# Full raw-Bass kernel for a latent-attention block with rope, followed by a gated ternary feed-forward block, each with layer norm and residual

A Trainium2 kernel in raw Bass, reviewed for correctness before it was run.

## The reference

~~~python
import numpy as np
import jax
import jax.numpy as jnp
def _softmax(x, axis=-1):
    return jax.nn.softmax(x, axis=axis)
def _gelu(x):
    return jax.nn.gelu(x, approximate=True)
def _silu(x):
    return jax.nn.silu(x)
def _sigmoid(x):
    return jax.nn.sigmoid(x)
def _layernorm(x, axis=-1, eps=1e-05):
    m = jnp.mean(x, axis=axis, keepdims=True)
    v = jnp.var(x, axis=axis, keepdims=True)
    return (x - m) / jnp.sqrt(v + eps)
def _scatter_add(tgt, idx, src, axis=0):
    return tgt.at[idx].add(src)
def _segment_sum(src, seg, n):
    return jax.ops.segment_sum(src, seg, n)
kernel_name = 'mk_sandwich_d1_jaxref_r8_5b6e8d'
def setup_inputs(seed: int=0):
    np.random.seed(seed)
    _w = jnp.asarray
    def _L0_attn_setup():
        import jax, jax.numpy as jnp
        import numpy as np
        D_MODEL, N_HEADS = (128, 16)
        D_H = D_MODEL // N_HEADS
        D_HR = D_H // 2
        D_LATENT = 32
        THETA = 10000.0
        def rope(x, theta=THETA):
            S, d = (x.shape[-2], x.shape[-1])
            inv = theta ** (-jnp.arange(0, d, 2, dtype=jnp.float32) / d)
            ang = jnp.arange(S, dtype=jnp.float32)[:, None] * inv
            cos, sin = (jnp.cos(ang), jnp.sin(ang))
            x1, x2 = (x[..., 0::2], x[..., 1::2])
            r1 = x1 * cos - x2 * sin
            r2 = x1 * sin + x2 * cos
            return jnp.stack([r1, r2], axis=-1).reshape(x.shape)
        key = jax.random.key(seed)
        ks = jax.random.split(key, 9)
        s = lambda fan_in: 1.0 / np.sqrt(fan_in)
        return {'x': jax.random.normal(ks[0], (4, 256, D_MODEL), jnp.float32), 'W_DQ': jax.random.normal(ks[1], (D_MODEL, D_LATENT), jnp.float32) * s(D_MODEL), 'W_UQ': jax.random.normal(ks[2], (D_LATENT, N_HEADS * D_H), jnp.float32) * s(D_LATENT), 'W_QR': jax.random.normal(ks[3], (D_LATENT, N_HEADS * D_HR), jnp.float32) * s(D_LATENT), 'W_DKV': jax.random.normal(ks[4], (D_MODEL, D_LATENT), jnp.float32) * s(D_MODEL), 'W_UK': jax.random.normal(ks[5], (D_LATENT, N_HEADS * D_H), jnp.float32) * s(D_LATENT), 'W_UV': jax.random.normal(ks[6], (D_LATENT, N_HEADS * D_H), jnp.float32) * s(D_LATENT), 'W_KR': jax.random.normal(ks[7], (D_MODEL, D_HR), jnp.float32) * s(D_MODEL), 'W_O': jax.random.normal(ks[8], (N_HEADS * D_H, D_MODEL), jnp.float32) * s(N_HEADS * D_H)}
    _L0_attn_in = _L0_attn_setup()
    def _L0_ffn_setup():
        import jax, jax.numpy as jnp
        import numpy as np
        D_IN, D_HID = (128, 512)
        def _ternary(key, shape):
            return jax.random.randint(key, shape, -1, 2).astype(jnp.float32)
        def _tlin(x, w, s):
            return jnp.einsum('bsi,oi->bso', x, w) * s
        key = jax.random.key(seed)
        ks = jax.random.split(key, 12)
        inv = lambda fan: 1.0 / np.sqrt(fan).astype(np.float32)
        return {'x': jax.random.normal(ks[0], (4, 256, D_IN), dtype=jnp.float32), 'w1_w': _ternary(ks[1], (D_HID, D_IN)), 'w1_s': jax.random.uniform(ks[2], (D_HID,), dtype=jnp.float32) * inv(D_IN), 'w2_w': _ternary(ks[3], (D_HID, D_IN)), 'w2_s': jax.random.uniform(ks[4], (D_HID,), dtype=jnp.float32) * inv(D_IN), 'h1_w': _ternary(ks[5], (D_HID, D_HID)), 'h1_s': jax.random.uniform(ks[6], (D_HID,), dtype=jnp.float32) * inv(D_HID), 'h2_w': _ternary(ks[7], (D_HID, D_HID)), 'h2_s': jax.random.uniform(ks[8], (D_HID,), dtype=jnp.float32) * inv(D_HID), 'w3_w': _ternary(ks[9], (D_IN, D_HID)), 'w3_s': jax.random.uniform(ks[10], (D_IN,), dtype=jnp.float32) * inv(D_HID)}
    _L0_ffn_in = _L0_ffn_setup()
    _d = {'L0_attn_x': _L0_attn_in['x'], 'L0_attn_W_DQ': _L0_attn_in['W_DQ'], 'L0_attn_W_UQ': _L0_attn_in['W_UQ'], 'L0_attn_W_QR': _L0_attn_in['W_QR'], 'L0_attn_W_DKV': _L0_attn_in['W_DKV'], 'L0_attn_W_UK': _L0_attn_in['W_UK'], 'L0_attn_W_UV': _L0_attn_in['W_UV'], 'L0_attn_W_KR': _L0_attn_in['W_KR'], 'L0_attn_W_O': _L0_attn_in['W_O'], 'L0_ffn_w1_w': _L0_ffn_in['w1_w'], 'L0_ffn_w1_s': _L0_ffn_in['w1_s'], 'L0_ffn_w2_w': _L0_ffn_in['w2_w'], 'L0_ffn_w2_s': _L0_ffn_in['w2_s'], 'L0_ffn_h1_w': _L0_ffn_in['h1_w'], 'L0_ffn_h1_s': _L0_ffn_in['h1_s'], 'L0_ffn_h2_w': _L0_ffn_in['h2_w'], 'L0_ffn_h2_s': _L0_ffn_in['h2_s'], 'L0_ffn_w3_w': _L0_ffn_in['w3_w'], 'L0_ffn_w3_s': _L0_ffn_in['w3_s']}
    _x0 = _d['L0_attn_x']
    _d['L0_attn_x'] = jax.random.normal(jax.random.fold_in(jax.random.key(seed), 1), (1, 2048, 128), dtype=_x0.dtype)
    del _x0
    return _d
def reference(L0_attn_x, L0_attn_W_DQ, L0_attn_W_UQ, L0_attn_W_QR, L0_attn_W_DKV, L0_attn_W_UK, L0_attn_W_UV, L0_attn_W_KR, L0_attn_W_O, L0_ffn_w1_w, L0_ffn_w1_s, L0_ffn_w2_w, L0_ffn_w2_s, L0_ffn_h1_w, L0_ffn_h1_s, L0_ffn_h2_w, L0_ffn_h2_s, L0_ffn_w3_w, L0_ffn_w3_s):
    def _L0_attn_ref(x, W_DQ, W_UQ, W_QR, W_DKV, W_UK, W_UV, W_KR, W_O):
        import jax, jax.numpy as jnp
        import numpy as np
        D_MODEL, N_HEADS = (128, 16)
        D_H = D_MODEL // N_HEADS
        D_HR = D_H // 2
        D_LATENT = 32
        THETA = 10000.0
        def rope(x, theta=THETA):
            S, d = (x.shape[-2], x.shape[-1])
            inv = theta ** (-jnp.arange(0, d, 2, dtype=jnp.float32) / d)
            ang = jnp.arange(S, dtype=jnp.float32)[:, None] * inv
            cos, sin = (jnp.cos(ang), jnp.sin(ang))
            x1, x2 = (x[..., 0::2], x[..., 1::2])
            r1 = x1 * cos - x2 * sin
            r2 = x1 * sin + x2 * cos
            return jnp.stack([r1, r2], axis=-1).reshape(x.shape)
        B, S, _ = x.shape
        d_qk = D_H + D_HR
        c_q = x @ W_DQ
        Qc = (c_q @ W_UQ).reshape(B, S, N_HEADS, D_H).transpose(0, 2, 1, 3)
        Qr = (c_q @ W_QR).reshape(B, S, N_HEADS, D_HR).transpose(0, 2, 1, 3)
        Qr = rope(Qr)
        c_kv = x @ W_DKV
        Kc = (c_kv @ W_UK).reshape(B, S, N_HEADS, D_H).transpose(0, 2, 1, 3)
        Kr = rope((x @ W_KR)[:, None, :, :])
        Kr = jnp.broadcast_to(Kr, (B, N_HEADS, S, D_HR))
        V = (c_kv @ W_UV).reshape(B, S, N_HEADS, D_H).transpose(0, 2, 1, 3)
        Q = jnp.concatenate([Qc, Qr], axis=-1)
        K = jnp.concatenate([Kc, Kr], axis=-1)
        scores = jnp.einsum('bhqd,bhkd->bhqk', Q, K)
        scores = jnp.clip(scores, -80.0, 80.0)
        causal = jnp.tril(jnp.ones((S, S), dtype=bool))
        scores = jnp.where(causal, scores, -jnp.inf)
        weights = jax.nn.softmax(scores / jnp.sqrt(jnp.float32(d_qk)), axis=-1)
        attn = jnp.einsum('bhqk,bhkd->bhqd', weights, V)
        attn = attn.transpose(0, 2, 1, 3).reshape(B, S, N_HEADS * D_H)
        return attn @ W_O
    def _L0_ffn_ref(x, w1_w, w1_s, w2_w, w2_s, h1_w, h1_s, h2_w, h2_s, w3_w, w3_s):
        import jax, jax.numpy as jnp
        import numpy as np
        D_IN, D_HID = (128, 512)
        def _ternary(key, shape):
            return jax.random.randint(key, shape, -1, 2).astype(jnp.float32)
        def _tlin(x, w, s):
            return jnp.einsum('bsi,oi->bso', x, w) * s
        h = jax.nn.silu(_tlin(x, w1_w, w1_s)) * _tlin(x, w2_w, w2_s)
        h = jax.nn.gelu(_tlin(h, h1_w, h1_s), approximate=False)
        h = jax.nn.gelu(_tlin(h, h2_w, h2_s), approximate=False)
        return _tlin(h, w3_w, w3_s)
    x = L0_attn_x
    x = x + _layernorm(_L0_attn_ref(_layernorm(x, axis=-1), L0_attn_W_DQ, L0_attn_W_UQ, L0_attn_W_QR, L0_attn_W_DKV, L0_attn_W_UK, L0_attn_W_UV, L0_attn_W_KR, L0_attn_W_O), axis=-1)
    x = x + _layernorm(_L0_ffn_ref(_layernorm(x, axis=-1), L0_ffn_w1_w, L0_ffn_w1_s, L0_ffn_w2_w, L0_ffn_w2_s, L0_ffn_h1_w, L0_ffn_h1_s, L0_ffn_h2_w, L0_ffn_h2_s, L0_ffn_w3_w, L0_ffn_w3_s), axis=-1)
    return x
_drawn_inputs = setup_inputs
def setup_inputs(seed=0):
    import zlib
    import numpy as np
    out = dict(_drawn_inputs(seed))
    spreads = {}
    factors = {}
    for name, (base, spread) in spreads.items():
        noise = np.random.default_rng([zlib.crc32(name.encode()), seed]).standard_normal(out[name].shape)
        drawn = base * np.exp(spread * noise) if base else spread * noise
        out[name] = jnp.asarray(drawn.astype(out[name].dtype))
    for name, factor in factors.items():
        out[name] = (out[name] * factor).astype(out[name].dtype)
    return out
~~~

## The kernel

A first version; none has passed the check yet.

The kernel computes the whole layer in one program on five hand-synchronised engines. Up projections and feed-forward products run as float32r matmuls over high and low halves. Scores run as one bf16 matmul over all nine products of three-way splits of Q and K, staged through DRAM. Attention skips the softmax maximum: it exponentiates, clips the exponentials, masks the diagonal block, and takes the denominator from a ones column beside V. SBUF is reused between the projection, attention and feed-forward phases by closing allocation stacks early.

~~~python
from contextlib import ExitStack
import numpy as np
import concourse.bass as bass
from concourse import mybir
F32 = mybir.dt.float32
F32R = mybir.dt.float32r
BF16 = mybir.dt.bfloat16
ALU = mybir.AluOpType
ACT = mybir.ActivationFunctionType
S = 2048
D = 128
H, DH, DR = 16, 8, 4
DQK = DH + DR
LAT = 32
HID = 512
MB = HID // 128
TILE = 512
NT = S // TILE
NB = TILE // 128
KB = S // 128
NQ = H // 4
PARTS = 3
ROWS = PARTS * PARTS * DQK
VW = DH + 1
EPS = 1e-5
SCALE = 1.0 / float(np.sqrt(np.float32(DQK)))
HI = float(np.exp(80.0 * SCALE))
LO = float(np.exp(-80.0 * SCALE))
PBUF = 4
SLOTS = 3
def steps():
    return [(t, kb, max(0, kb - NB * t) * 128) for t in range(NT) for kb in range(NB * (t + 1))]
STEPS = steps()
NSTEP = len(STEPS)
LAST = [NB * (t + 1) * (t + 2) // 2 for t in range(NT)]
def build(nc, x, wdown, wup, table, ident, mask, wo, w12, h12, w3, scales, out):
    with ExitStack() as ctx:
        def sb(name, shape, dt=F32, stack=ctx):
            return stack.enter_context(nc.sbuf_tensor(name, shape, dt))
        def sem(name):
            return ctx.enter_context(nc.semaphore(name))
        x_sb = sb("x_sb", [128, KB, D])
        attn = sb("attn", [128, KB, D])
        id_sb = sb("id_sb", [128, 128])
        wo_sb = sb("wo_sb", [128, D])
        sc_sb = sb("sc_sb", [128, 4 * MB + 1])
        w12h = sb("w12h", [128, 2, HID], F32R)
        w12l = sb("w12l", [128, 2, HID], F32R)
        h12h = sb("h12h", [128, 2, MB, HID], F32R)
        h12l = sb("h12l", [128, 2, MB, HID], F32R)
        w3h = sb("w3h", [128, MB, D], F32R)
        w3l = sb("w3l", [128, MB, D], F32R)
        stat = sb("stat", [128, NB, 6])
        mv = sb("mv", [128, NB, 2])
        var_eps = sb("var_eps", [128, NB])
        rstd = sb("rstd", [128, NB])
        neg_half = sb("neg_half", [128, NB])
        att = ExitStack()
        w_raw = sb("w_raw", [128, 2 * MB * HID], stack=att)
        v_all = sb("v_all", [128, KB, NQ, 4 * VW], stack=att)
        v_quad = sb("v_quad", [128, KB, 4, VW], stack=att)
        k_st = sb("k_st", [ROWS, 4, S], BF16, stack=att)
        q_st = sb("q_st", [ROWS, 4, S], BF16, stack=att)
        zeros = sb("zeros", [128, TILE], stack=att)
        msk = sb("msk", [128, 128], stack=att)
        acc_sb = sb("acc_sb", [128, TILE], stack=att)
        rcp = sb("rcp", [128, NB, 4], stack=att)
        proj = ExitStack()
        xn = sb("xn", [128, NB, D], stack=proj)
        xnT = sb("xnT", [128, TILE], stack=proj)
        wd_sb = sb("wd_sb", [128, 3 * 128], stack=proj)
        up_raw = sb("up_raw", [128, 512], stack=proj)
        up_sb = sb("up_sb", [128, 512], F32R, stack=proj)
        tab = sb("tab", [128, S], stack=proj)
        c_sb = [sb(f"c{i}_sb", [128, TILE], F32R, stack=proj) for i in range(2)]
        parts = [sb(f"part{i}", [128 if i < 2 else 64, PARTS, TILE], BF16, stack=proj) for i in range(4)]
        resid = [sb(f"resid{i}", [128 if i < 2 else 64, TILE], stack=proj) for i in range(4)]
        rope = [[sb(f"rope{i}{j}", [64, TILE], stack=proj) for j in range(3)] for i in range(2)]
        proj.close()
        p_sb = sb("p_sb", [128, PBUF, 4, TILE], stack=att)
        att.close()
        ffn = ExitStack()
        x1 = sb("x1", [128, KB, D], stack=ffn)
        xb = sb("xb", [128, NB, D], stack=ffn)
        nb = sb("nb", [128, NB], stack=ffn)
        attnT = sb("attnT", [128, TILE], stack=ffn)
        xn2 = sb("xn2", [128, NB, D], stack=ffn)
        xTh = sb("xTh", [128, S], F32R, stack=ffn)
        xTl = sb("xTl", [128, S], F32R, stack=ffn)
        g_h = [[sb(f"g{i}{j}h", [128, MB, TILE], F32R, stack=ffn) for j in range(2)] for i in range(2)]
        g_l = [[sb(f"g{i}{j}l", [128, MB, TILE], F32R, stack=ffn) for j in range(2)] for i in range(2)]
        g_f = [sb(f"gf{i}", [128, TILE], stack=ffn) for i in range(3)]
        s_f = [sb(f"sf{i}", [128, TILE], stack=ffn) for i in range(2)]
        u_f = sb("u_f", [128, TILE], stack=ffn)
        y_sb = sb("y_sb", [128, TILE], stack=ffn)
        o_sb = sb("o_sb", [128, NB, D], stack=ffn)
        ffn.close()
        ps = ctx.enter_context(nc.psum_tensor("ps", [128, 8, TILE], F32))
        B_TR, B_C, B_KR, B_QC, B_QR, B_KC, B_V = 0, 1, 3, 4, 5, 6, 7
        B_ACC = 6
        q_dram = nc.dram_tensor("q_parts", [H, PARTS, DQK, S], BF16).ap()
        k_dram = nc.dram_tensor("k_parts", [H, DQK, PARTS, S], BF16).ap()
        x_in = [sem(f"x_in{t}") for t in range(NT)]
        consts_in = sem("consts_in")
        ffnw_in = sem("ffnw_in")
        up_split = sem("up_split")
        ffnw_split = sem("ffnw_split")
        ones_set = sem("ones_set")
        ln_step = sem("ln_step")
        var_ready = sem("var_ready")
        stats_seen = sem("stats_seen")
        rstd_ready = sem("rstd_ready")
        xn_ready = sem("xn_ready")
        tr_done = sem("tr_done")
        xnT_ready = sem("xnT_ready")
        down_done = sem("down_done")
        c_hi = sem("c_hi")
        c_lo = sem("c_lo")
        up_done = sem("up_done")
        v_copied = sem("v_copied")
        rope_mul = sem("rope_mul")
        rope_done = sem("rope_done")
        part0 = sem("part0")
        resid0 = sem("resid0")
        part1 = sem("part1")
        part2 = sem("part2")
        parts_out = sem("parts_out")
        k_in = [sem(f"k_in{t}") for t in range(NT)]
        q_in = [sem(f"q_in{t}") for t in range(NT)]
        v_in = sem("v_in")
        scores_done = sem("scores_done")
        exp_done = sem("exp_done")
        clip_done = sem("clip_done")
        pv_done = sem("pv_done")
        acc_zero = sem("acc_zero")
        acc_out = sem("acc_out")
        accT_done = sem("accT_done")
        rcp_done = sem("rcp_done")
        attn_done = sem("attn_done")
        att_end = sem("att_end")
        at_done = sem("at_done")
        attnT_ready = sem("attnT_ready")
        wo_done = sem("wo_done")
        ln2_step = sem("ln2_step")
        xb_ready = sem("xb_ready")
        x1_ready = sem("x1_ready")
        xn2_ready = sem("xn2_ready")
        t2_done = sem("t2_done")
        xTh_ready = sem("xTh_ready")
        xTl_ready = sem("xTl_ready")
        ff_mm = sem("ff_mm")
        ff_act = sem("ff_act")
        ff_dve = sem("ff_dve")
        g_ready = sem("g_ready")
        hi_step = sem("hi_step")
        yT_done = sem("yT_done")
        ln3_step = sem("ln3_step")
        yb_ready = sem("yb_ready")
        o_ready = sem("o_ready")
        o_out = sem("o_out")
        block = ctx.enter_context(nc.Block())
        N_CONST = 7
        LN2, LN3 = 6, 3
        UPS = 4
        plan = [("up", a, m, g) for a in range(2) for m in range(MB) for g in range(2)]
        plan += [("h1", a, m, 0) for a in range(2) for m in range(MB)]
        plan += [("h2", a, m, 0) for a in range(2) for m in range(MB)]
        plan += [("down", a, 0, 0) for a in range(2)]
        FF_BANKS = 6
        n_act = n_dve = 0
        reader = []
        for stage, a, m, g in plan:
            if stage == "up" and g == 1:
                n_dve += 1
                reader.append(("dve", n_dve))
            else:
                n_act += 1
                reader.append(("act", n_act))
        N_MM, N_ACT, N_DVE = len(plan), n_act, n_dve
        N_G = 3 * 2 * MB
        def g_count(stage, a, m):
            return {"up": 0, "h1": 2 * MB, "h2": 4 * MB}[stage] + a * MB + m + 1
        @block.sync
        def _(sp):
            x_t = x.rearrange("o (t n p) d -> t p (o n) d", t=NT, p=128)
            sp.dma_start(x_sb[:, 0:NB, :], x_t[0]).then_inc(x_in[0], 16)
            sp.dma_start(id_sb[:], ident).then_inc(consts_in, 16)
            sp.dma_start(wd_sb[:], wdown).then_inc(consts_in, 16)
            sp.dma_start(up_raw[:], wup).then_inc(consts_in, 16)
            sp.dma_start(tab[:], table).then_inc(consts_in, 16)
            sp.dma_start(msk[:], mask).then_inc(consts_in, 16)
            sp.dma_start(wo_sb[:], wo).then_inc(consts_in, 16)
            sp.dma_start(sc_sb[:], scales).then_inc(consts_in, 16)
            for t in range(1, NT):
                sp.dma_start(x_sb[:, NB * t:NB * (t + 1), :], x_t[t]).then_inc(x_in[t], 16)
            sp.dma_start(w_raw[:, 0:2 * HID].rearrange("p (g m) -> p g m", g=2), w12.rearrange("g p m -> p g m")).then_inc(ffnw_in, 16)
            sp.dma_start(w_raw[:, 2 * HID:2 * HID + MB * D].rearrange("p (k m) -> p k m", k=MB),
                         w3.rearrange("(k p) m -> p k m", p=128)).then_inc(ffnw_in, 16)
            with sp.Fori(0, NT) as t:
                cols = bass.ds(t * TILE, TILE)
                for n in range(4):
                    sp.wait_ge(part2, t * 4 + n + 1)
                    is_k, d0, dn = n % 2, (0 if n < 2 else DH), (DH if n < 2 else DR)
                    for i in range(PARTS):
                        if is_k:
                            dst = k_dram[:, d0:d0 + dn, i, cols]
                        else:
                            dst = q_dram[:, i, d0:d0 + dn, cols]
                        sp.dma_start(dst, parts[n][:, i, :]).then_inc(parts_out, 16)
            def load_q(quad, t):
                for i in range(PARTS):
                    for j in range(4):
                        src = q_dram[bass.ds(quad * 4 + j, 1), i, :, t * TILE:(t + 1) * TILE]
                        src = src.rearrange("o d n -> (o d) n").unsqueeze(1).to_broadcast([DQK, PARTS, TILE])
                        sp.dma_start(q_st[i * PARTS * DQK:(i + 1) * PARTS * DQK, j, t * TILE:(t + 1) * TILE],
                                     src).then_inc(q_in[t], 16)
            def load_k(quad, t):
                for i in range(PARTS):
                    src = k_dram[bass.ds(quad * 4, 4), :, :, t * TILE:(t + 1) * TILE]
                    sp.dma_start(k_st[i * PARTS * DQK:(i + 1) * PARTS * DQK, :, t * TILE:(t + 1) * TILE],
                                 src.rearrange("h d j n -> (d j) h n")).then_inc(k_in[t], 16)
            sp.wait_ge(parts_out, 16 * NT * 4 * PARTS)
            for t in range(NT):
                load_k(0, t)
                load_q(0, t)
            sp.wait_ge(ffnw_split, 4)
            sp.dma_start(w_raw[:, :].rearrange("p (g k m) -> p g k m", g=2, k=MB), h12.rearrange("g (k p) m -> p g k m", p=128)).then_inc(ffnw_in, 16)
            with sp.Fori(0, NQ - 1) as q:
                for t in range(NT - 1):
                    sp.wait_ge(scores_done, q * (2 * NSTEP) + 2 * LAST[t])
                    load_q(q + 1, t)
                for c in range(NT):
                    sp.wait_ge(scores_done, q * (2 * NSTEP) + 2 * (LAST[NT - 2] + NB * (c + 1)))
                    load_k(q + 1, c)
                load_q(q + 1, NT - 1)
            with sp.Fori(0, NT) as t:
                sp.wait_ge(o_ready, t + 1)
                sp.dma_start(out.rearrange("o (n p) d -> p (o n) d", p=128)[:, bass.ds(t * NB, NB), :], o_sb[:]).then_inc(o_out, 16)
            sp.wait_ge(o_out, 16 * NT)
        @block.gpsimd
        def _(pool):
            pool.memset(v_all[:], 1.0).then_inc(ones_set, 1)
            pool.memset(neg_half[:], -0.5).then_inc(ones_set, 1)
            pool.memset(zeros[:], 0.0).then_inc(ones_set, 1)
            pool.wait_ge(ones_set, 3)
            def inverse_root(nth):
                pool.wait_ge(var_ready, nth + 1)
                pool.tensor_tensor(rstd[:], var_eps[:], neg_half[:], ALU.pow).then_inc(rstd_ready, 1)
            with pool.Fori(0, NT) as t:
                inverse_root(t)
                for n in range(4):
                    pool.wait_ge(resid0, t * 4 + n + 1)
                    pool.wait_ge(parts_out, t * (16 * 4 * PARTS))
                    pool.tensor_tensor(parts[n][:, 1, :], resid[n][:], zeros[0:resid[n].shape[0], :], ALU.add).then_inc(part1, 1)
                    pool.wait_ge(part1, t * 4 + n + 1)
                    pool.tensor_tensor(parts[n][:, 2, :], resid[n][:], parts[n][:, 1, :], ALU.subtract).then_inc(part2, 1)
            def v_stage(quad, c):
                return pool.tensor_tensor(v_quad[:, NB * c:NB * (c + 1), :, :].rearrange("p k h v -> p k (h v)"),
                                          v_all[:, NB * c:NB * (c + 1), bass.ds(quad, 1), :].rearrange("p k o v -> p k (o v)"),
                                          zeros[:, 0:NB * 4 * VW].rearrange("p (k v) -> p k v", k=NB), ALU.add)
            pool.wait_ge(v_copied, NT)
            for c in range(NT):
                v_stage(0, c).then_inc(v_in, 1)
            raw12 = w_raw[:, 0:2 * HID].rearrange("p (g m) -> p g m", g=2)
            raw3 = w_raw[:, 2 * HID:2 * HID + MB * D].rearrange("p (k m) -> p k m", k=MB)
            rawh = w_raw[:, :].rearrange("p (g k m) -> p g k m", g=2, k=MB)
            pool.wait_ge(ffnw_in, 32)
            pool.tensor_copy(w12h[:], raw12).then_inc(ffnw_split, 1)
            pool.tensor_copy(w3h[:], raw3).then_inc(ffnw_split, 1)
            pool.wait_ge(ffnw_split, 2)
            pool.tensor_tensor(w12l[:], raw12, w12h[:].bitcast(F32), ALU.subtract).then_inc(ffnw_split, 1)
            pool.tensor_tensor(w3l[:], raw3, w3h[:].bitcast(F32), ALU.subtract).then_inc(ffnw_split, 1)
            pool.wait_ge(ffnw_in, 48)
            pool.tensor_copy(h12h[:], rawh).then_inc(ffnw_split, 1)
            pool.wait_ge(ffnw_split, 5)
            pool.tensor_tensor(h12l[:], rawh, h12h[:].bitcast(F32), ALU.subtract).then_inc(ffnw_split, 1)
            with pool.Fori(0, NQ - 1) as q:
                for c in range(NT):
                    pool.wait_ge(pv_done, q * NSTEP + (LAST[NT - 2] + NB * (c + 1)))
                    v_stage(q + 1, c).then_inc(v_in, 1)
            with pool.Fori(NT, 4 * NT) as nth:
                inverse_root(nth)
        @block.scalar
        def _(act):
            with act.Fori(0, NT) as t:
                act.wait_ge(tr_done, t + 1)
                act.wait_ge(down_done, t * 3)
                act.activation(xnT[:], ps[:, B_TR, :], ACT.Copy).then_inc(xnT_ready, 1)
                for i in range(2):
                    act.wait_ge(down_done, t * 3 + i + 1)
                    act.wait_ge(up_done, t * UPS)
                    act.activation(c_sb[i][:], ps[:, B_C + i, :], ACT.Copy).then_inc(c_hi, 1)
                for n in range(2):
                    act.wait_ge(up_done, t * UPS + (1, 3)[n])
                    act.wait_ge(parts_out, t * (16 * 4 * PARTS))
                    act.activation(parts[n][:, 0, :], ps[:, (B_QC, B_KC)[n], :], ACT.Copy).then_inc(part0, 1)
                act.wait_ge(up_done, t * UPS + 4)
                act.wait_ge(ones_set, 3)
                for n in range(NB):
                    dst = v_all[:, bass.ds(t * NB + n, 1), :, :].rearrange("p o q (h v) -> p (o q h) v", v=VW)
                    cp = act.activation(dst[:, :, 0:DH], ps[:, B_V, n * 128:(n + 1) * 128].rearrange("p (h v) -> p h v", v=DH), ACT.Copy)
                cp.then_inc(v_copied, 1)
                for n in range(2, 4):
                    act.wait_ge(rope_done, t * 2 + n - 1)
                    act.activation(parts[n][:, 0, :], rope[n - 2][2][:], ACT.Copy).then_inc(part0, 1)
            act.wait_ge(part2, NT * 4)
            act.wait_ge(parts_out, 16 * NT * 4 * PARTS)
            with act.Fori(0, NQ) as q:
                for s, (t, kb, c0) in enumerate(STEPS):
                    act.wait_ge(pv_done, q * NSTEP + max(0, s - PBUF + 1))
                    for half in range(2):
                        h = 2 * s + half
                        act.wait_ge(scores_done, q * (2 * NSTEP) + h + 1)
                        slot = 2 * (h % SLOTS)
                        act.activation(p_sb[:, s % PBUF, 2 * half:2 * half + 2, c0:], ps[:, slot:slot + 2, c0:],
                                       ACT.Exp, scale=SCALE).then_inc(exp_done, 1)
            for t in range(NT):
                act.wait_ge(at_done, t + 1)
                act.wait_ge(wo_done, t)
                act.activation(attnT[:], ps[:, 0, :], ACT.Copy).then_inc(attnT_ready, 1)
                act.wait_ge(ln2_step, t * LN2 + 3)
                for n in range(NB):
                    i = act.activation(xb[:, n, :], x_sb[:, t * NB + n, :], ACT.Identity, bias=nb[:, n:n + 1])
                i.then_inc(xb_ready, 1)
                act.wait_ge(t2_done, t + 1)
                act.activation(xTh[:, t * TILE:(t + 1) * TILE], ps[:, 2, :], ACT.Copy).then_inc(xTh_ready, 1)
            with act.Fori(0, NT // 2) as u:
                n_s = n_g = 0
                for o, (stage, a, m, g) in enumerate(plan):
                    bank = o % FF_BANKS
                    if stage == "up":
                        if g == 1:
                            continue
                        act.wait_ge(ff_mm, u * N_MM + o + 1)
                        act.wait_ge(ff_dve, u * N_DVE + max(0, n_s - 1))
                        act.activation(s_f[n_s % 2][:], ps[:, bank, :], ACT.Silu, scale=sc_sb[:, m:m + 1]).then_inc(ff_act, 1)
                        n_s += 1
                    elif stage == "down":
                        act.wait_ge(ff_mm, u * N_MM + o + 1)
                        act.wait_ge(yT_done, u * 2 + a)
                        act.activation(y_sb[:], ps[:, bank, :], ACT.Copy, scale=sc_sb[:, 4 * MB:4 * MB + 1]).then_inc(ff_act, 1)
                        act.wait_ge(ln3_step, (u * 2 + a) * LN3 + 3)
                        for n in range(NB):
                            i = act.activation(xb[:, n, :], x1[:, bass.ds((u * 2 + a) * NB + n, 1), :].rearrange("p o d -> p (o d)"), ACT.Identity, bias=nb[:, n:n + 1])
                        i.then_inc(yb_ready, 1)
                    else:
                        k = {"h1": 2, "h2": 3}[stage]
                        act.wait_ge(ff_mm, u * N_MM + o + 1)
                        act.wait_ge(g_ready, u * N_G + max(0, 2 * MB + n_g - 2))
                        act.activation(g_f[n_g % 3][:], ps[:, bank, :], ACT.Gelu, scale=sc_sb[:, k * MB + m:k * MB + m + 1]).then_inc(ff_act, 1)
                        n_g += 1
        @block.vector
        def _(dve):
            dve.wait_ge(consts_in, 16 * N_CONST)
            dve.tensor_copy(up_sb[:], up_raw[:]).then_inc(up_split, 1)
            dve.wait_ge(up_split, 1)
            for g in (1, 3):
                r = slice(32 * g, 32 * g + 32)
                dve.tensor_tensor(up_sb[r, :], up_raw[r, :], up_sb[r, :].bitcast(F32), ALU.subtract).then_inc(up_split, 1)
            for t in range(1, NT):
                dve.wait_ge(x_in[t], 16)
            dve.wait_ge(x_in[0], 16)
            def layer_norm_stats(src, steps_sem, base, nth):
                for n in range(NB):
                    i = dve.bn_stats(stat[:, n, :], src(n))
                i.then_inc(steps_sem, 1)
                dve.wait_ge(steps_sem, base + 1)
                dve.sem_inc(stats_seen, 1)
                for n in range(NB):
                    i = dve.bn_aggr(mv[:, n, :], stat[:, n, :])
                i.then_inc(steps_sem, 1)
                dve.wait_ge(steps_sem, base + 2)
                dve.tensor_scalar(var_eps[:], mv[:, :, 1], EPS, None, ALU.add).then_inc(var_ready, 1)
                dve.wait_ge(rstd_ready, nth + 1)
            with dve.Fori(0, NT) as t:
                layer_norm_stats(lambda n: x_sb[:, bass.ds(t * NB + n, 1), :].rearrange("p o d -> p (o d)"), ln_step, t * 2, t)
                dve.wait_ge(tr_done, t)
                for n in range(NB):
                    i = dve.tensor_scalar(xn[:, n, :], x_sb[:, bass.ds(t * NB + n, 1), :].rearrange("p o d -> p (o d)"),
                                          mv[:, n, 0:1], rstd[:, n:n + 1], ALU.subtract, ALU.mult)
                i.then_inc(xn_ready, 1)
                for i in range(2):
                    dve.wait_ge(c_hi, t * 2 + i + 1)
                    dve.tensor_tensor(c_sb[i][64:128, :], ps[64:128, B_C + i, :], c_sb[i][64:128, :].bitcast(F32),
                                      ALU.subtract).then_inc(c_lo, 1)
                for i, (bank, ready) in enumerate(((B_QR, (up_done, t * UPS + 2)), (B_KR, (down_done, t * 3 + 3)))):
                    dve.wait_ge(*ready)
                    dve.wait_ge(part0, t * 4)
                    dve.tensor_tensor(rope[i][0][:], ps[0:64, bank, :], tab[0:64, bass.ds(t * TILE, TILE)], ALU.mult)
                    dve.tensor_tensor(rope[i][1][:], ps[64:128, bank, :], tab[64:128, bass.ds(t * TILE, TILE)], ALU.mult).then_inc(rope_mul, 1)
                    dve.wait_ge(rope_mul, t * 2 + i + 1)
                    dve.tensor_tensor(rope[i][2][:], rope[i][0][:], rope[i][1][:], ALU.add).then_inc(rope_done, 1)
                for n in range(4):
                    dve.wait_ge(part0, t * 4 + n + 1)
                    dve.wait_ge(part2, t * 4)
                    src = ps[:, (B_QC, B_KC)[n], :] if n < 2 else rope[n - 2][2][:]
                    dve.tensor_tensor(resid[n][:], src, parts[n][:, 0, :], ALU.subtract).then_inc(resid0, 1)
            dve.wait_ge(v_copied, NT)
            dve.wait_ge(resid0, 4 * NT)
            dve.memset(ps[:, B_ACC:B_ACC + 2, :], 0.0).then_inc(acc_zero, 1)
            dve.wait_ge(acc_zero, 1)
            def clip(q, s, half):
                t, kb, c0 = STEPS[s]
                dve.wait_ge(exp_done, q * (2 * NSTEP) + 2 * s + half + 1)
                p = p_sb[:, s % PBUF, 2 * half:2 * half + 2, :]
                if kb < NB * t:
                    i = dve.tensor_scalar(p, p, LO, HI, ALU.max, ALU.min)
                else:
                    d = p[:, :, c0:c0 + 128]
                    i = dve.scalar_tensor_tensor(d, d, LO, msk[:].unsqueeze(1).to_broadcast([128, 2, 128]), ALU.max, ALU.min)
                    if c0 + 128 < TILE:
                        r = p[:, :, c0 + 128:]
                        i = dve.tensor_scalar(r, r, LO, HI, ALU.max, ALU.min)
                i.then_inc(clip_done, 1)
            def evacuate(q, t):
                dve.wait_ge(pv_done, q * NSTEP + LAST[t])
                dve.wait_ge(accT_done, q * NT + t)
                dve.tensor_copy(acc_sb[:], ps[:, B_ACC + t % 2, :]).then_inc(acc_out, 1)
            def normalise(q, t):
                dve.wait_ge(accT_done, q * NT + t + 1)
                bank = ps[:, B_ACC + t % 2, :].rearrange("p (n h v) -> p n h v", n=NB, h=4)
                dve.reciprocal(rcp[:], bank[:, :, :, DH]).then_inc(rcp_done, 1)
                dve.wait_ge(rcp_done, q * NT + t + 1)
                dst = attn[:, NB * t:NB * (t + 1), bass.ds(q * (4 * DH), 4 * DH)].rearrange("p n (h v) -> p n h v", h=4)
                dve.tensor_tensor(dst, bank[:, :, :, 0:DH], rcp[:].unsqueeze(3).to_broadcast([128, NB, 4, DH]), ALU.mult).then_inc(attn_done, 1)
            with dve.Fori(0, NQ) as q:
                for s, (t, kb, c0) in enumerate(STEPS):
                    for half in range(2):
                        clip(q, s, half)
                    if t > 0 and kb == 2:
                        evacuate(q, t - 1)
                    if t > 0 and kb == 5:
                        normalise(q, t - 1)
                evacuate(q, NT - 1)
                normalise(q, NT - 1)
            for t in range(NT):
                dve.wait_ge(wo_done, t + 1)
                layer_norm_stats(lambda n: ps[:, 1, n * D:(n + 1) * D], ln2_step, t * LN2, NT + 2 * t)
                dve.scalar_tensor_tensor(nb[:], mv[:, :, 0], -1.0, rstd[:], ALU.mult, ALU.mult).then_inc(ln2_step, 1)
                dve.wait_ge(xb_ready, t + 1)
                for n in range(NB):
                    i = dve.scalar_tensor_tensor(x1[:, t * NB + n, :], ps[:, 1, n * D:(n + 1) * D], rstd[:, n:n + 1], xb[:, n, :], ALU.mult, ALU.add)
                i.then_inc(ln2_step, 1)
                dve.wait_ge(ln2_step, t * LN2 + 4)
                layer_norm_stats(lambda n: x1[:, t * NB + n, :], ln2_step, t * LN2 + 4, NT + 2 * t + 1)
                dve.wait_ge(t2_done, t)
                for n in range(NB):
                    i = dve.tensor_scalar(xn2[:, n, :], x1[:, t * NB + n, :], mv[:, n, 0:1], rstd[:, n:n + 1], ALU.subtract, ALU.mult)
                i.then_inc(xn2_ready, 1)
                dve.wait_ge(xTh_ready, t + 1)
                dve.tensor_tensor(xTl[:, t * TILE:(t + 1) * TILE], ps[:, 2, :], xTh[:, t * TILE:(t + 1) * TILE].bitcast(F32),
                                  ALU.subtract).then_inc(xTl_ready, 1)
            def split_g(full, hi, lo, hi_count):
                dve.tensor_copy(hi, full).then_inc(hi_step, 1)
                dve.wait_ge(hi_step, hi_count)
                dve.tensor_tensor(lo, full, hi.bitcast(F32), ALU.subtract).then_inc(g_ready, 1)
            with dve.Fori(0, NT // 2) as u:
                n_g = n_hi = 0
                for o, (stage, a, m, g) in enumerate(plan):
                    bank = o % FF_BANKS
                    engine, count = reader[o]
                    if stage == "up" and g == 1:
                        dve.wait_ge(ff_mm, u * N_MM + o + 1)
                        dve.wait_ge(ff_act, u * N_ACT + reader[o - 1][1])
                        dve.wait_ge(g_ready, u * N_G + n_hi)
                        dve.scalar_tensor_tensor(u_f[:], ps[:, bank, :], sc_sb[:, MB + m:MB + m + 1], s_f[(count - 1) % 2][:],
                                                 ALU.mult, ALU.mult).then_inc(ff_dve, 1)
                        dve.wait_ge(ff_dve, u * N_DVE + count)
                        n_hi += 1
                        split_g(u_f[:], g_h[0][a][:, m, :], g_l[0][a][:, m, :], u * N_G + n_hi)
                    elif stage in ("h1", "h2"):
                        gen = {"h1": 1, "h2": 0}[stage]
                        dve.wait_ge(ff_act, u * N_ACT + count)
                        n_hi += 1
                        split_g(g_f[n_g % 3][:], g_h[gen][a][:, m, :], g_l[gen][a][:, m, :], u * N_G + n_hi)
                        n_g += 1
                    elif stage == "down":
                        tile = u * 2 + a
                        dve.wait_ge(yT_done, tile + 1)
                        layer_norm_stats(lambda n: ps[:, 6 + a, n * D:(n + 1) * D], ln3_step, tile * LN3, 3 * NT + tile)
                        dve.scalar_tensor_tensor(nb[:], mv[:, :, 0], -1.0, rstd[:], ALU.mult, ALU.mult).then_inc(ln3_step, 1)
                        dve.wait_ge(yb_ready, tile + 1)
                        dve.wait_ge(o_out, tile * 16)
                        for n in range(NB):
                            i = dve.scalar_tensor_tensor(o_sb[:, n, :], ps[:, 6 + a, n * D:(n + 1) * D], rstd[:, n:n + 1], xb[:, n, :], ALU.mult, ALU.add)
                        i.then_inc(o_ready, 1)
        @block.tensor
        def _(pe):
            pe.wait_ge(consts_in, 16 * N_CONST)
            pe.wait_ge(up_split, 3)
            with pe.Fori(0, NT) as t:
                pe.wait_ge(xn_ready, t + 1)
                pe.wait_ge(xnT_ready, t)
                for n in range(NB):
                    i = pe.transpose(ps[:, B_TR, n * 128:(n + 1) * 128], xn[:, n, :], id_sb[:])
                i.then_inc(tr_done, 1)
                pe.wait_ge(xnT_ready, t + 1)
                pe.wait_ge(c_lo, t * 2)
                for i in range(2):
                    pe.matmul(ps[:, B_C + i, :], wd_sb[:, i * 128:(i + 1) * 128], xnT[:], start=True, stop=True).then_inc(down_done, 1)
                pe.wait_ge(rope_mul, t * 2)
                pe.matmul(ps[:, B_KR, :], wd_sb[:, 256:384], xnT[:], start=True, stop=True).then_inc(down_done, 1)
                pe.wait_ge(c_lo, t * 2 + 1)
                pe.wait_ge(resid0, t * 4)
                pe.matmul(ps[:, B_QC, :], up_sb[:, 0:128], c_sb[0][:], start=True, stop=True).then_inc(up_done, 1)
                pe.matmul(ps[:, B_QR, :], up_sb[:, 128:256], c_sb[0][:], start=True, stop=True).then_inc(up_done, 1)
                pe.wait_ge(c_lo, t * 2 + 2)
                pe.matmul(ps[:, B_KC, :], up_sb[:, 256:384], c_sb[1][:], start=True, stop=True).then_inc(up_done, 1)
                pe.wait_ge(v_copied, t)
                for n in range(NB):
                    i = pe.matmul(ps[:, B_V, n * 128:(n + 1) * 128], c_sb[1][:, n * 128:(n + 1) * 128], up_sb[:, 384:512], start=True, stop=True)
                i.then_inc(up_done, 1)
            def scores(q, h):
                s, half = h // 2, h % 2
                t, kb, c0 = STEPS[s]
                if kb == 0 and half == 0:
                    pe.wait_ge(q_in[t], (q + 1) * (16 * PARTS * 4))
                if kb == NB * t and half == 0:
                    pe.wait_ge(k_in[t], (q + 1) * (16 * PARTS))
                pe.wait_ge(exp_done, q * (2 * NSTEP) + max(0, h - SLOTS + 1))
                for j in range(2):
                    i = pe.matmul(ps[:, 2 * (h % SLOTS) + j, c0:], k_st[:, 2 * half + j, kb * 128:(kb + 1) * 128],
                                  q_st[:, 2 * half + j, t * TILE + c0:(t + 1) * TILE], start=True, stop=True)
                i.then_inc(scores_done, 1)
            def weigh(q, s):
                t, kb, c0 = STEPS[s]
                pe.wait_ge(clip_done, q * (2 * NSTEP) + 2 * s + 2)
                if kb == NB * t:
                    pe.wait_ge(v_in, q * NT + t + 1)
                if kb == 0:
                    pe.wait_ge(attn_done, q * NT + max(0, t - 1))
                for j in range(4):
                    i = pe.matmul(ps[32 * j:32 * j + VW, B_ACC + t % 2, c0:], v_quad[:, kb, j, :], p_sb[:, s % PBUF, j, c0:],
                                  start=(kb == 0), stop=(kb == NB * (t + 1) - 1))
                i.then_inc(pv_done, 1)
            def turn(q, t):
                pe.wait_ge(acc_out, q * NT + t + 1)
                for n in range(NB):
                    i = pe.transpose(ps[:, B_ACC + t % 2, n * 128:(n + 1) * 128], acc_sb[:, n * 128:(n + 1) * 128], id_sb[:])
                i.then_inc(accT_done, 1)
            LAG = 2
            pe.wait_ge(resid0, 4 * NT)
            pe.wait_ge(v_copied, NT)
            pe.wait_ge(acc_zero, 1)
            with pe.Fori(0, NQ) as q:
                for s in range(NSTEP + LAG):
                    if s < NSTEP:
                        scores(q, 2 * s)
                        scores(q, 2 * s + 1)
                    if s >= LAG:
                        weigh(q, s - LAG)
                        t, kb, _ = STEPS[s - LAG]
                        if t > 0 and kb == 2:
                            turn(q, t - 1)
                turn(q, NT - 1)
            pe.wait_ge(attn_done, NQ * NT)
            for t in range(NT):
                for n in range(NB):
                    i = pe.transpose(ps[:, 0, n * 128:(n + 1) * 128], attn[:, t * NB + n, :], id_sb[:])
                i.then_inc(at_done, 1)
                pe.wait_ge(attnT_ready, t + 1)
                pe.wait_ge(ln2_step, max(0, (t - 1) * LN2 + 4))
                for n in range(NB):
                    i = pe.matmul(ps[:, 1, n * D:(n + 1) * D], attnT[:, n * 128:(n + 1) * 128], wo_sb[:], start=True, stop=True)
                i.then_inc(wo_done, 1)
                pe.wait_ge(xn2_ready, t + 1)
                pe.wait_ge(xTl_ready, t)
                for n in range(NB):
                    i = pe.transpose(ps[:, 2, n * 128:(n + 1) * 128], xn2[:, n, :], id_sb[:])
                i.then_inc(t2_done, 1)
            pe.wait_ge(ffnw_split, 6)
            pe.wait_ge(xTl_ready, NT)
            def product(bank, terms):
                n, last = 0, 3 * len(terms) - 1
                for wait, wh, wl, ah, al in terms:
                    if wait is not None:
                        pe.wait_ge(g_ready, wait)
                    for w, v in ((wh, ah), (wh, al), (wl, ah)):
                        i = pe.matmul(ps[:, bank, :], w, v, start=(n == 0), stop=(n == last))
                        n += 1
                i.then_inc(ff_mm, 1)
            with pe.Fori(0, NT // 2) as u:
                for o, (stage, a, m, g) in enumerate(plan):
                    bank = o % FF_BANKS
                    if o < FF_BANKS:
                        pe.wait_ge(ff_act, u * N_ACT)
                        pe.wait_ge(ff_dve, u * N_DVE)
                    else:
                        engine, count = reader[o - FF_BANKS]
                        if engine == "act":
                            pe.wait_ge(ff_act, u * N_ACT + count)
                        else:
                            pe.wait_ge(ff_dve, u * N_DVE + count)
                    cols = slice(m * 128, (m + 1) * 128)
                    if stage == "up":
                        tok = bass.ds((u * 2 + a) * TILE, TILE)
                        product(bank, [(None, w12h[:, g, cols], w12l[:, g, cols], xTh[:, tok], xTl[:, tok])])
                    elif stage == "h1":
                        product(bank, [(u * N_G + g_count("up", a, k), h12h[:, 0, k, cols], h12l[:, 0, k, cols],
                                        g_h[0][a][:, k, :], g_l[0][a][:, k, :]) for k in range(MB)])
                    elif stage == "h2":
                        product(bank, [(u * N_G + g_count("h1", a, k), h12h[:, 1, k, cols], h12l[:, 1, k, cols],
                                        g_h[1][a][:, k, :], g_l[1][a][:, k, :]) for k in range(MB)])
                    else:
                        product(bank, [(u * N_G + g_count("h2", a, k), w3h[:, k, :], w3l[:, k, :],
                                        g_h[0][a][:, k, :], g_l[0][a][:, k, :]) for k in range(MB)])
                for a in range(2):
                    pe.wait_ge(ff_act, u * N_ACT + reader[N_MM - 2 + a][1])
                    pe.wait_ge(o_ready, u * 2)
                    for n in range(NB):
                        i = pe.transpose(ps[:, 6 + a, n * 128:(n + 1) * 128], y_sb[:, n * 128:(n + 1) * 128], id_sb[:])
                    i.then_inc(yT_done, 1)
def kernel(L0_attn_x, L0_attn_W_DQ, L0_attn_W_UQ, L0_attn_W_QR, L0_attn_W_DKV, L0_attn_W_UK, L0_attn_W_UV,
           L0_attn_W_KR, L0_attn_W_O, L0_ffn_w1_w, L0_ffn_w1_s, L0_ffn_w2_w, L0_ffn_w2_s, L0_ffn_h1_w, L0_ffn_h1_s,
           L0_ffn_h2_w, L0_ffn_h2_s, L0_ffn_w3_w, L0_ffn_w3_s):
    import concourse.bacc as bacc
    from concourse.bass_utils import run_bass_kernel_spmd
    a = np.asarray
    swap = np.arange(H * DR) ^ 1
    kr = np.tile(a(L0_attn_W_KR), (1, H))
    wup = np.concatenate([a(L0_attn_W_UQ), a(L0_attn_W_QR), a(L0_attn_W_QR)[:, swap], a(L0_attn_W_UK), a(L0_attn_W_UV)], axis=1)
    inv = np.float32(10000.0) ** (-np.arange(0, DR, 2, dtype=np.float32) / np.float32(DR))
    angle = (np.arange(S, dtype=np.float32)[:, None] * inv).T.astype(np.float64)
    cos = np.repeat(np.cos(angle), 2, axis=0)
    sin = np.repeat(np.sin(angle), 2, axis=0) * np.array([-1.0, 1.0, -1.0, 1.0])[:, None]
    arrays = {
        "x": a(L0_attn_x),
        "wdown": np.concatenate([np.tile(a(L0_attn_W_DQ), (1, 4)), np.tile(a(L0_attn_W_DKV), (1, 4)), kr, kr[:, swap]], axis=1),
        "wup": np.tile(wup, (4, 1)),
        "table": np.concatenate([np.tile(cos, (H, 1)), np.tile(sin, (H, 1))]).astype(np.float32),
        "ident": np.eye(128, dtype=np.float32),
        "mask": np.where(np.arange(128)[None, :] >= np.arange(128)[:, None], np.float32(HI), np.float32(0)),
        "wo": a(L0_attn_W_O),
        "w12": np.stack([a(L0_ffn_w1_w).T, a(L0_ffn_w2_w).T]),
        "h12": np.stack([a(L0_ffn_h1_w).T, a(L0_ffn_h2_w).T]),
        "w3": a(L0_ffn_w3_w).T,
"scales": np.concatenate([a(v).reshape(-1, 128) for v in (L0_ffn_w1_s, L0_ffn_w2_s, L0_ffn_h1_s, L0_ffn_h2_s, L0_ffn_w3_s)]).T,
    }
    nc = bacc.Bacc("TRN2", target_bir_lowering=False, num_devices=1)
    ins, args = {}, {}
    for name, v in arrays.items():
        v = np.ascontiguousarray(v)
        ins["in_" + name] = v
        args[name] = nc.dram_tensor("in_" + name, v.shape, F32, kind="ExternalInput").ap()
    args["out"] = nc.dram_tensor("out", (1, S, D), F32, kind="ExternalOutput").ap()
    build(nc, **args)
    r = run_bass_kernel_spmd(nc, [ins], core_ids=[0])
    return r.results[0]["out"]
~~~

## The check

The check is the build for the chip, then a run in the instruction-level simulator with its race detector on. The run must end, and the outputs must be finite and agree with the reference within bounds. The ways it can end:

A. it passes
B. a data race: two accesses to the same memory (SBUF, PSUM or DRAM) that nothing orders, a PSUM bank conflict among them
C. a semaphore race: a wait that different increments can meet, or an increment or clear that is not ordered with a wait and can change what the wait sees
D. deadlock or hang: instructions wait on each other for ever, whether the build finds the cycle, the simulator stops, or the run times out
E. NaN or inf turns up in an output or on the way
F. wrong values: finite, but they differ from the reference by more than the check allows
G. a read of memory that was never written or still holds another tile's data, or an access out of bounds
H. the build refuses the kernel: no space, an operand or instruction that the hardware rules do not allow, or a check of the builder such as low-precision accumulation
I. the chip stops the program with an error

## The review, before the run

**Space.** Permanent tensors take about 62.7 KB per partition, the `att` set before `p_sb` 65.3 KB and `proj` 54.8 KB. The peak is about 183 KB, which fits. PSUM is exactly `ps` with eight banks.

**Aliasing.**
- `p_sb` covers `xn` through `parts`. ACT first waits on `part2`, `parts_out` and, in the loop, `up_done` at `t * UPS + 4`. These cover the PE, Pool, DVE and DMA readers.
- The `ffn` set covers `w_raw`, `v_all`, `k_st`, `q_st` and `p_sb`. The first writer is ACT into `attnT`, after `at_done`. PE by then has waited for `attn_done` 16, every `k_in` and `q_in`, and `v_in` 16. Pool raises `v_in` 5 only after the `h12l` split, so its `w_raw` reads are finished.

**Projection, per trip.** `down_done` rises 3, `up_done` 4, `c_hi` and `c_lo` 2, and `part0`, `resid0` and `part2` 4. All waits match. `parts_out` rises 12×16 = 192, equal to `16 * 4 * PARTS`. No DMA of trip t can issue before all of trip t-1 landed, because Pool waits first, so no partial count can satisfy a wait. Banks read by both ACT and DVE (`B_C`, `B_QC`, `B_KC`) are ordered by `c_hi` and `part0`.

**Attention.**
- `LAST` is 4, 12, 24, 40 and `NSTEP` is 40.
- Score half h uses slot h%3 and waits for h-2 exponentials, which frees h-3. At a new q it waits for all 80.
- `p_sb` reuse waits `s - PBUF + 1`, which is correct for four buffers.
- `load_k(q+1, c)` waits for 24+4(c+1) steps, the last use of chunk c. `v_stage` uses the same count on `pv_done`.
- `evacuate(t-1)` after step `LAST[t-1]+2` needs `weigh` up to s-3, which PE issues one iteration earlier. `turn` comes at iteration `LAST[t-1]+4`, before the step at which DVE normalises. No cycle was found.
- The accumulator bank waits for `attn_done` at t-1, which is tile t-2.

**Accumulator rows.** Each head writes 9 of 32 rows, but `acc_sb` copies all 128. The memset makes the rest finite at first; later they hold old transposed data, also finite, and only columns 0 to 8 of each group of 32 are read. Four heads start groups in one bank on different quadrants. The Trainium skill's PSUM page gives the clearing region as bank by quadrant, so they are independent.

**Post-attention.** `ln2_step` rises 6 per tile and PE waits `(t - 1) * LN2 + 4`, the last read of bank 1. Pool's `inverse_root` numbers 4 to 15 match `NT + 2 * t`, `NT + 2 * t + 1` and `3 * NT + tile`.

**Feed-forward.** There are 34 products, 26 ACT readers, 8 DVE readers and 24 `g_ready`. Bank reuse waits for `reader[o - 6]`. `g_f` reuse waits `8 + n_g - 2`, correct for three buffers; `s_f` waits `n_s - 1`, correct for two. `y_sb` waits on `yT_done`. PE issues both down products before the transposes, and neither depends on the tail, so the tail cannot lock. `o_sb` waits on `o_out`.

**Same-engine reads after writes.** `rope_mul`, `hi_step`, `rcp_done`, `ff_dve`, `part1` and the layer-norm counters each guard one.

**Numerics.** Copies 0 to 3 of the latent rows give hi·hi, hi·lo, lo·hi and lo·lo. The rope sign table matches the interleaved pairs. Clipping after exp is monotone and therefore equivalent. Ternary weights make the omitted lo·lo product exactly zero. `scales` yields 17 columns in the order indexed.

**Least trust.** The builder deserves it. `sp.dma_start(dst, parts[n][:, i, :])` pairs [16, 8, 512] with [128, 512], and `load_q` pairs [12, 3, 512] with [36, 512]. Element counts and order agree, and the SBUF side keeps partitions in dim 0, as the Trainium skill's DMA page requires. Also less certain are `ACT.Copy` with a per-partition scale, Pool `pow`, and fp32 outputs starting at partition 96. The Trainium skill's TensorE page allows the last.

Chances: A 62%, B 8%, C 3%, D 4%, E 3%, F 7%, G 3%, H 9%, I 1%.

Forecast: A

## The result

The version passed the check.

## Why

The run shows the build was accepted, the program ended, the race detector stayed quiet and the values agreed. It does not say which line carried which part. What follows is read from the code, and every slip named is not run.

**Score slots and `p_sb`.** Half h writes slot h%3, last used by half h-3. `pe.wait_ge(exp_done, q * (2 * NSTEP) + max(0, h - SLOTS + 1))` asks for h-2 exponentials, so half h-3 is read. Exponentials of step s write buffer s%4, and `max(0, s - PBUF + 1)` asks for s-3 weighings, so step s-4 is finished. One less in the first wait would let PE write a half that ACT is still reading. The second looks spare: PE issues the scores of step s, which ACT waits for, after weighing s-3, so step s-4 is finished by PE's program order too.

**PE and DVE meeting at a tile's end.** Let L be `LAST[t-1]`. DVE evacuates tile t-1 after clipping step L+2. It needs weighing L-1, which PE issues in iteration L+1. PE reaches `turn(q, t - 1)` in iteration L+4, after scores L+4, and the copy it waits for needs only scores L+2. DVE normalises after step L+5, past that turn. Had evacuation stood at `kb == 5`, it would need scores L+5, which PE places behind the waiting turn, and both engines would stop.

**Accumulation over shrinking columns.** `start=(kb == 0)` always comes with c0 = 0, so the first matmul covers all 512 columns before later blocks use `c0:`. The four heads start at partitions 0, 32, 64 and 96. The Trainium skill's PSUM page says a start clears the written bits of one bank only in the 32-partition quadrants it writes, so one head's start leaves the others' bits alone. Two heads in one quadrant would share those bits, and the page says that groups on different partitions of one quadrant are not independent.

**The 108 score rows.** `load_q` broadcasts Q part i over three rows, one for each K part j, so row i*36 + d*3 + j holds Q_i[d]. `"h d j n -> (d j) h n"` puts K_j[d] in the same row. The contraction is therefore all nine products. Rows in `(j d)` order would pair the wrong channels and give wrong values.

**Reloads for the next group of heads.** Every K chunk is last read in tile 3, so `load_k(q + 1, c)` waits for 2 * (24 + 4(c+1)) score halves. Waiting on `LAST[c]` would overwrite chunks still needed. `v_stage` uses the same rule on `pv_done`.

**Reused SBUF.** `p_sb` is 32,768 bytes and lies over `xn` through about half of `parts[3]`. `act.wait_ge(part2, NT * 4)` and `act.wait_ge(parts_out, 16 * NT * 4 * PARTS)` close the Pool and DMA readers. A second chain gives the same order: the first exponential waits for scores, scores wait for `q_in`, and SP issues those loads after its own wait on the full `parts_out` count.

**DMA counts.** `parts_out` is shared by 48 stores, but it is waited on only at 192 per trip, and no store of trip t can start before trip t-1's total. `ffnw_in` at 32 counts only the first two loads, since the third waits for `ffnw_split` 4.

**Mask and clip.** Scores are [k, q], and the mask keeps columns at or above the row. Max with `LO`, then min with HI or 0, gives the clipped exponential or exactly zero.

**Feed-forward.** `g_h[0]` is rewritten by h2 results while h1 once read it. DVE writes only after the h2 product, which PE issues after every h1 matmul.

**Not settled.** No variant with a wait removed is shown, so a wait may be needed or merely spare. The margin of the numerical agreement is not shown either. Scores above about 307 would overflow the exponential before the clip. Nothing shown says how near the inputs come.

## On a chip

A pass in the simulator leaves accuracy open: nothing shown gives the chip's rounding of float32r operands or of Pool `pow`. It also leaves timing open: the code's waits order the bank and buffer accesses, but no chip run is shown.

## The review in hindsight

The forecast was right. What decided it was counting waits against slot use with numbers: "slot h%3 and waits for h-2 exponentials, which frees h-3", the matching count for `p_sb`, and the iteration at which `turn` falls against DVE's evacuation. Those are the places where a race or a deadlock was most likely, and each can be settled by reading the code.

Three points were passed over, though none was a fault. The row pairing of `k_st` and `q_st` was checked only as "Element counts and order agree". Working out i*36 + d*3 + j on both sides was needed to exclude wrong values. The shrinking `c0` was not tied to `start=(kb == 0)`: the first matmul covers all 512 columns only because c0 is 0 there. The diagonal mask, with its max and then min, was covered only by the remark that clipping after exp is monotone. That says nothing of whether the mask keeps the right side.

The place named as least trusted, operand forms the builder might refuse, was fair, since only a build could close it.

## What to carry to other kernels

In a hand-synchronised kernel, write each reuse wait as "slot n needs the reader of n minus depth" and check it at the first steps and at the turn of the outer loop. For two engines that wait on each other, list the program order on both sides and find the last instruction each wait depends on. Where several accumulation groups that each begin with a start are open at once in a PSUM bank, check that they sit in different 32-partition quadrants and, as in this kernel, that the first matmul covers every column used later. Where operands are staged through memory, derive the row index on both sides, since equal shapes do not show equal order.
